# A change to a kernel

A Trainium2 kernel in Tile. Each change is traced through the code before it is run; then its result is given, and at the end why.

## The inputs

From the reference program:

~~~python
kernel_name = 'mk_xattn_ffn_d2_seqx_r8_9b742b'
~~~

The reference program's inputs, by name, type and shape:

~~~text
x: float32 [128, 64, 128]
ctx_1024: float32 [128, 64, 128]
mask_SxS2_ik0: int32 [64, 64]
mask_Bx1x1xS2_if1: int32 [128, 1, 1, 64]
L0_xattn_Wq: float32 [128, 128]
L0_xattn_bq: float32 [128]
L0_xattn_Wk: float32 [128, 128]
L0_xattn_bk: float32 [128]
L0_xattn_Wv: float32 [128, 128]
L0_xattn_bv: float32 [128]
L0_xattn_Wo: float32 [128, 128]
L0_xattn_bo: float32 [128]
L0_ffn_Wr: float32 [8, 128]
L0_ffn_Wqkv: float32 [8, 128, 384]
L0_ffn_Wo: float32 [8, 128, 128]
L1_xattn_sa_wq: float32 [128, 128]
L1_xattn_sa_bq: float32 [128]
L1_xattn_sa_wk: float32 [128, 128]
L1_xattn_sa_bk: float32 [128]
L1_xattn_sa_wv: float32 [128, 128]
L1_xattn_sa_bv: float32 [128]
L1_xattn_sa_wo: float32 [128, 128]
L1_xattn_sa_bo: float32 [128]
L1_xattn_ca_wq: float32 [128, 128]
L1_xattn_ca_bq: float32 [128]
L1_xattn_ca_wk: float32 [128, 128]
L1_xattn_ca_bk: float32 [128]
L1_xattn_ca_wv: float32 [128, 128]
L1_xattn_ca_bv: float32 [128]
L1_xattn_ca_wo: float32 [128, 128]
L1_xattn_ca_bo: float32 [128]
L1_xattn_ff_w1: float32 [128, 512]
L1_xattn_ff_b1: float32 [512]
L1_xattn_ff_w2: float32 [512, 128]
L1_xattn_ff_b2: float32 [128]
L1_xattn_g1: float32 [128]
L1_xattn_b1: float32 [128]
L1_xattn_g2: float32 [128]
L1_xattn_b2: float32 [128]
L1_xattn_g3: float32 [128]
L1_xattn_b3: float32 [128]
L1_ffn_router_w: float32 [16, 128]
L1_ffn_bias: float32 [16]
L1_ffn_gate_w: float32 [16, 128, 128]
L1_ffn_up_w: float32 [16, 128, 128]
L1_ffn_down_w: float32 [16, 128, 128]
L1_ffn_sh_gate_w: float32 [128, 256]
L1_ffn_sh_up_w: float32 [128, 256]
L1_ffn_sh_down_w: float32 [256, 128]
~~~

## The kernel

This version passes the check below. Parts that the changes do not touch are left out, as marked.

~~~python
import math
from contextlib import ExitStack, contextmanager
import numpy as np
import concourse.bass as bass
import concourse.tile as tile
from concourse import mybir
from concourse.masks import make_identity
from concourse._compat import with_exitstack
F32 = mybir.dt.float32
I32 = mybir.dt.int32
AF = mybir.ActivationFunctionType
ALU = mybir.AluOpType
AX = mybir.AxisListType
PSUM = bass.MemoryType.PSUM
DRAM = bass.MemoryType.DRAM
P = 128
S = 64
NB = 8
CH = NB * S
T = CH // P
NH = 16
HD = P // NH
NP = NH // 2
NR = 4
E0 = 8
KT = 8
ROT = 64
E1 = 16
NG, TKG, TOPK = 4, 2, 4
EPG = E1 // NG
NEG = -1.0e30
HUGE = 3.0e38
VECS = [
    "L0_xattn_bq", "L0_xattn_bk", "L0_xattn_bv",
# ... lines 35 to 38 left out
ROWS = [
    "L0_xattn_bo", "L1_xattn_sa_bo", "L1_xattn_ca_bo", "L1_xattn_ff_b2",
    "L1_xattn_g1", "L1_xattn_b1", "L1_xattn_g2", "L1_xattn_b2", "L1_xattn_g3", "L1_xattn_b3",
]
MATS = [
    "L0_xattn_Wq", "L0_xattn_Wk", "L0_xattn_Wv", "L0_xattn_Wo",
    "L1_xattn_sa_wq", "L1_xattn_sa_wk", "L1_xattn_sa_wv", "L1_xattn_sa_wo",
    "L1_xattn_ca_wq", "L1_xattn_ca_wk", "L1_xattn_ca_wv", "L1_xattn_ca_wo",
]
C_M4, C_BM, C_RK, C_COS, C_SIN, C_TRI, C_END = 0, 4, 132, 134, 198, 262, 518
def rearranged(a, pattern, **sizes):
    sides = []
    for side in pattern.split("->"):
        groups, inside = [], False
        for w in side.replace("(", " ( ").replace(")", " ) ").split():
            if w in "()":
                inside = w == "("
                groups += [[]] if inside else []
            elif inside:
                groups[-1].append(w)
            else:
                groups.append([w])
        sides.append(groups)
    left, right = sides
    for g, n in zip(left, a.shape):
        known = math.prod(sizes[w] for w in g if w in sizes)
        sizes.update({w: n // known for w in g if w not in sizes})
    names = [w for g in left for w in g]
    a = a.reshape([sizes[w] for w in names]).transpose([names.index(w) for g in right for w in g])
    return a.reshape([math.prod(sizes[w] for w in g) for g in right])
class Banks:
    def __init__(self, pool, slots):
        self.tile, self.slots = pool.tile, slots
class Buf:
    def __init__(self, pool, shape, name, tag, slots, dtype, real=None, turn=None):
        self.name, self.turn, self.line = name, turn, False
        self.pool, self.shape, self.tag, self.slots, self.dtype, self.real = pool, shape, tag, slots, dtype, real
        self.writers, self.readers, self.left, self.free_at, self.slot = [], [], 0, 0.0, None
class View:
    def __init__(self, buf, shadow, steps=()):
        self.buf, self.shadow, self.steps = buf, shadow, steps
    def __getitem__(self, k):
        return View(self.buf, self.shadow[k], self.steps + (("__getitem__", (k,), {}),))
    def rearrange(self, pattern, **kw):
        return View(self.buf, rearranged(self.shadow, pattern, **kw), self.steps + (("rearrange", (pattern,), kw),))
    def unsqueeze(self, i):
        return View(self.buf, np.expand_dims(self.shadow, i), self.steps + (("unsqueeze", (i,), {}),))
    def to_broadcast(self, shape):
        return View(self.buf, np.broadcast_to(self.shadow, shape), self.steps + (("to_broadcast", (shape,), {}),))
    def place(self):
        v = self.buf.real
        for name, args, kw in self.steps:
            v = getattr(v, name)(*args, **kw)
        return v
def elements(v):
    shape = v.shadow.shape if isinstance(v, View) else v.shape
    return math.prod(shape[1:])
def large(v):
    if isinstance(v, View):
        return not isinstance(v.buf.pool, Banks) and elements(v) > 1
    return hasattr(v, "shape") and elements(v) > 1
class Op:
    def __init__(self, n, engine, chunk):
        self.n, self.engine, self.chunk = n, engine, chunk
        self.calls, self.us, self.late, self.mode = [], 0.0, 0.1, None
        self.deps, self.then, self.waits, self.ready, self.start, self.end = set(), [], 0, 0.0, 0.0, 0.0
        self.bufs, self.news, self.line_up, self.done = [], [], [], False
class Plan:
    def __init__(self, tc, window, prompt=(), pace=0):
        self.prompt, self.pace = prompt, pace
        self.tc, self.nc, self.window = tc, tc.nc, window
        self.ops, self.chunk, self.group = [], 0, None
        self.tags, self.turns = {}, {}
        nc = tc.nc
        self.V, self.A, self.G, self.T, self.Y = (
            Recorder(self, e, n) for e, n in ((nc.vector, "V"), (nc.scalar, "A"), (nc.gpsimd, "G"), (nc.tensor, "T"), (nc.sync, "Y"))
        )
    def new(self, pool, shape, name, slots=None, dtype=F32, tag=None, in_turn=False):
        tag = name if tag is None else tag
        slots = pool.slots[tag] if isinstance(pool, Banks) else slots
        turn = None
        if in_turn:
            turn = self.turns.setdefault(tag, [0, 0])
            turn[0] += 1
            turn = (turn, turn[0])
        return View(Buf(pool, shape, name, tag, slots, dtype, turn=turn), np.broadcast_to(np.int8(0), shape))
    def held(self, tile):
        return View(Buf(None, list(tile.shape), None, None, 0, None, tile), np.broadcast_to(np.int8(0), list(tile.shape)))
    @contextmanager
    def one(self, us=None, line_up=()):
        self.group = []
        yield
        calls, self.group = self.group, None
        op = self._add(calls, us)
        op.line_up = [v.buf for v in line_up]
        for b in op.line_up:
            b.line = True
    def record(self, engine, eng, method, args, kw):
        call = (engine, eng, method, args, kw)
        if self.group is not None:
            self.group.append(call)
        else:
            self._add([call], None)
# ... lines 142 to 148 left out
        for engine, _, method, args, kw in calls:
# ... lines 150 to 180 left out
    def free_slots(self, b):
        return self.tags.setdefault((id(b.pool), b.tag), [0.0] * b.slots)
    def leaves(self, op, b):
        return all(
            all(d.done or b in d.bufs for d in x.deps) and all(min(self.free_slots(n)) < math.inf for n in x.news)
            for x in op.then if b in x.bufs
        )
    def run(self):
# ... lines 189 to 265 left out
        for op in order:
            for b in op.news:
                b.real = b.pool.tile(b.shape, b.dtype, name=b.name, tag=f"{b.tag}.{b.slot}", bufs=1)
# ... lines 269 to 274 left out
class Recorder:
    def __init__(self, plan, eng, name):
        self.plan, self.eng, self.name = plan, eng, name
    def __getattr__(self, method):
        return lambda *args, **kw: self.plan.record(self.name, self.eng, method, args, kw)
def duration(engine, method, out, args, kw):
    n = elements(out)
    if engine == "T":
# ... lines 283 to 286 left out
        one = max(0.00084 * n, 0.00087 * max(m, 64))
# ... lines 288 to 291 left out
    ins = [v for v in (*args[1:], *kw.values()) if hasattr(v, "shape") or isinstance(v, View)]
    n = max([n, *map(elements, ins)])
    if engine == "A":
        scaled = hasattr(kw.get("scale"), "shape") or isinstance(kw.get("scale"), View)
        return (0.35 if scaled else 0.06) + n * 0.00083, 0.2, None
    if engine == "V":
        return 0.06 + n / 960 + (0.12 if method == "tensor_scalar" and len(ins) == 3 and n > P else 0.0), 0.15, None
    if kw.get("op") == ALU.pow or ALU.pow in args:
        return 1.0, 0.1, None
    whole = [v for v in ins if isinstance(v, View) and not any(k[0] == "to_broadcast" for k in v.steps)]
    return 0.1 + n * (0.0023 if len(whole) > 1 and min(map(elements, whole)) == n else 0.0019), 0.1, None
@with_exitstack
def two_layers(ctx: ExitStack, tc: tile.TileContext, a: dict, out: bass.AP):
    nc = tc.nc
    n_seq = a["x"].shape[0]
    NCH = n_seq // NB
    const = ctx.enter_context(tc.tile_pool(name="const", bufs=1))
    kept = ctx.enter_context(tc.tile_pool(name="kept", bufs=1, space=DRAM))
    ident = const.tile([P, P], F32, name="ident")
    make_identity(nc, ident)
    cst = const.tile([P, C_END], F32, name="cst")
    nc.sync.dma_start(out=cst, in_=a["consts"])
    vec = const.tile([P, len(VECS) + 4], F32, name="vec")
    nc.sync.dma_start(out=vec, in_=a["vecs"])
    col = {n: vec[:, i : i + 1] for i, n in enumerate(VECS)}
    ff_b1 = [vec[:, len(VECS) + i : len(VECS) + i + 1] for i in range(4)]
    mats = const.tile([P, len(MATS), P], F32, name="mats")
    nc.scalar.dma_start(out=mats, in_=a["mats"].rearrange("m i o -> i m o"))
    mat = {n: mats[:, i, :] for i, n in enumerate(MATS)}
    rows_t = const.tile([P, len(ROWS), P], F32, name="rows_t")
    nc.scalar.dma_start(out=rows_t, in_=a["rows"].unsqueeze(0).to_broadcast([P, len(ROWS), P]))
    row = {n: rows_t[:, i, :] for i, n in enumerate(ROWS)}
    over_t = lambda r: r.unsqueeze(1).to_broadcast([P, T, P])
    ones = const.tile([P, S], F32, name="ones")
    nc.vector.memset(ones, 1.0)
    powers = const.tile([P, 4], F32, name="powers")
    for i, v in enumerate((-0.5, 0.5, 1.0e-5, -1.0)):
        nc.vector.memset(powers[:, i : i + 1], v)
    x_mid = [kept.tile([P, T, P], F32, name=f"xm{c}", tag=f"xm{c}") for c in range(NCH)]
    c_mid = [kept.tile([P, CH], F32, name=f"cm{c}", tag=f"cm{c}") for c in range(NCH)]
    def normed(pl, src, sb, affine=False, role="", n=3):
        V, A, G = pl.V, pl.A, pl.G
        st = pl.new(sb, [P, T, 6], "ln_st", 2, tag="ln_st" + role)
        mv = pl.new(sb, [P, T, 2], "ln_mv", 2, tag="ln_mv" + role)
        for t in range(T):
            V.bn_stats(st[:, t], src[:, t])
        for t in range(T):
            V.bn_aggr(mv[:, t], st[:, t])
        rs = pl.new(sb, [P, T], "ln_rs", 2, tag="ln_rs" + role)
        same = lambda i: powers[:, i : i + 1].to_broadcast([P, T])
        if affine:
            G.tensor_tensor(rs, mv[:, :, 1], same(1), ALU.pow)
            G.tensor_tensor(rs, rs, same(2), ALU.add)
            V.reciprocal(rs, rs)
        else:
            G.tensor_tensor(rs, mv[:, :, 1], same(2), ALU.add)
            G.tensor_tensor(rs, rs, same(0), ALU.pow)
        off = pl.new(sb, [P, T], "ln_off", 2, tag="ln_off" + role)
        G.tensor_tensor(off, mv[:, :, 0], rs, ALU.mult)
        G.tensor_tensor(off, off, same(3), ALU.mult)
        z = pl.new(sb, [P, T, P], "z", n, tag="z" + role)
        for t in range(T):
            A.activation(z[:, t], src[:, t], AF.Identity, bias=off[:, t : t + 1], scale=rs[:, t : t + 1])
        return z
    def turned(pl, src, sb, ps, tag, gamma=None, beta=None, dst=None, role="", n=2):
        p = pl.new(ps, [P, CH], "tr_ps", tag=tag)
        with pl.one():
            for t in range(T):
                pl.T.transpose(p[:, t * P : (t + 1) * P], src[:, t], ident)
        if dst is None:
            dst = pl.new(sb, [P, CH], "zT", n, tag="zT" + role)
        if gamma is None:
            pl.A.copy(dst, p)
        else:
            pl.V.tensor_scalar(dst, p, gamma, beta, ALU.mult, ALU.add)
        return dst
    V1 = HD + 1
    class Attention:
        def __init__(self, pl, pool, ps, n_v, n_kx, s, t, o="o"):
            one = pool("at1")
            self.pl, self.sb, self.ps, self.n_kx, self.s, self.t, self.o = pl, pool("at2"), ps, n_kx, s, t, o
            v_bd = [one.tile([P, NB, NP, 2 * V1], F32, name=f"v_bd{i}", tag=f"v_bd{i}") for i in range(n_v)]
# ... lines 374 to 379 left out
            for w in ("L0_xattn_", "L1_xattn_sa_", "L1_xattn_ca_"):
                self.bk[w] = one.tile([P, NR], F32, name=f"bk{len(self.bk)}", tag=f"bk{len(self.bk)}")
                nc.vector.tensor_scalar(self.bk[w], cst[:, C_M4 : C_M4 + NR], col[w + "bk"], None, ALU.mult)
            self.n = 0
        def run(self, c, zT, kvT, w, resid, dst, mask=None, role=""):
# ... lines 385 to 388 left out
            V, A, G, T_ = pl.V, pl.A, pl.G, pl.T
# ... lines 390 to 475 left out
    def biases(m, raw):
        nc.vector.tensor_copy(m, raw)
        nc.vector.tensor_scalar(m, m, 0.0, NEG, ALU.is_equal, ALU.mult)
    def query_key_mask(pool, src):
        raw = pool.tile([P, S], I32, name="qk_raw")
        for j in range(2):
            nc.sync.dma_start(out=raw[j * S : (j + 1) * S], in_=src)
        m = pool.tile([P, S], F32, name="qk_m")
        biases(m, raw)
        return lambda t: m.unsqueeze(1).unsqueeze(1).to_broadcast([P, 2, NR, S])
    def key_mask(pl, sb, c, src):
        raw = pl.new(sb, [P, T, S], "k_raw", 1, dtype=I32)
        two = src[c * NB : (c + 1) * NB].rearrange("(t j) k -> j t k", j=2)
        for j in range(2):
            pl.Y.dma_start(out=raw[j * S : (j + 1) * S], in_=two[j].unsqueeze(0).to_broadcast([S, T, S]))
        m = pl.new(sb, [P, T, S], "k_m", 2, in_turn=True)
        pl.V.tensor_copy(m, raw)
        pl.V.tensor_scalar(m, m, 0.0, NEG, ALU.is_equal, ALU.mult)
        return lambda t: m[:, t : t + 2].unsqueeze(2).to_broadcast([P, 2, NR, S])
    def routed_attention(x):
        NS = 2 * NB
        with ExitStack() as st:
            pool = lambda name, bufs=1, **kw: st.enter_context(tc.tile_pool(name=name, bufs=bufs, **kw))
            one, sb = pool("ra1"), pool("ra2")
            ps = banks(pool, a=4, b=4)
            pl = Plan(tc, 3)
            V, A, G, T_ = pl.V, pl.A, pl.G, pl.T
            wqkv = one.tile([P, E0, 3 * P], F32, name="wqkv")
            nc.sync.dma_start(out=wqkv, in_=a["L0_ffn_Wqkv"].rearrange("e i j -> i e j"))
            wo = one.tile([P, E0, P], F32, name="ra_wo")
            nc.scalar.dma_start(out=wo, in_=a["L0_ffn_Wo"].rearrange("e j i -> j e i"))
            wr = one.tile([P, 2 * P - E0], F32, name="wr")
            nc.vector.memset(wr, 0.0)
            nc.sync.dma_start(out=wr[:, P - E0 : P], in_=a["L0_ffn_WrT"])
            spread = one.tile([P, P, KT], F32, name="spread")
            nc.vector.tensor_copy(spread, ident.unsqueeze(2).to_broadcast([P, P, KT]))
            def route(g):
                z = [normed(pl, xs[2 * g + i], sb) for i in range(2)]
                zT = [turned(pl, t, sb, ps, "b") for t in z]
                psl = pl.new(ps, [P, S], "psl", tag="b")
                with pl.one():
                    for j in range(NS):
                        T_.matmul(
                            psl, lhsT=wr[:, P - E0 - E0 * j : 2 * P - E0 - E0 * j],
                            rhs=zT[j // NB][:, (j % NB) * S : (j % NB + 1) * S], start=j == 0, stop=j == NS - 1,
                        )
                rows = pl.new(sb, [P, 2, S], "rows", 2)
                sig = rows[:, 1, :]
                A.activation(sig, psl, AF.Sigmoid)
                top = pl.new(sb, [P, KT], "top", 1)
                V.max(out=top, in_=sig)
                left = pl.new(sb, [P, S], "left", 1)
                V.match_replace(out=left, in_to_replace=top, in_values=sig, imm_value=-1.0)
                taken = pl.new(sb, [P, S], "taken", 1)
                V.tensor_scalar(taken, left, 0.0, None, ALU.is_lt)
                cum = pl.new(sb, [P, S], "cum", 1)
                V.tensor_tensor_scan(cum, ones[:, :S], taken, 0.0, ALU.mult, ALU.add)
                V.tensor_tensor(rows[:, 0, :], cum, taken, ALU.mult)
                return z, rows
            def slots(t):
                return t.rearrange("p (e b r) -> p b e r", e=E0, b=NB)
            def natural(t):
                return t.rearrange("p (b e r) -> p b e r", e=E0, b=NB)
            xs = [pl.held(t) for t in x]
            na = lambda shape, name: pl.new(ps, shape, name, tag="a")
            nb = lambda shape, name: pl.new(ps, shape, name, tag="b")
            ns = lambda shape, name, n=2: pl.new(sb, shape, name, n)
            for c in range(NCH):
                pl.chunk = c
                if c % 2 == 0:
                    zs, rows = route(c // 2)
                z = zs[c % 2]
                psr = na([P, 4, 2, S], "psr")
                with pl.one():
                    for t in range(4):
                        at = (c % 2) * S + 16 * t
                        T_.matmul(
                            psr[:, t].rearrange("p u s -> p (u s)"),
                            lhsT=spread[:, at : at + 16, :].rearrange("p a r -> p (a r)"),
                            rhs=rows.rearrange("p u s -> p (u s)"), start=True, stop=True,
                        )
                hot = ns([P, 4, 2, S], "hot")
                for b2 in range(2):
                    V.tensor_scalar(
                        hot[:, :, b2, :], psr[:, :, 0, :], cst[:, C_RK + b2 : C_RK + b2 + 1], None, ALU.is_equal
                    )
                gated = ns([P, 4, 2, S], "gated")
                for b2 in range(2):
                    V.tensor_tensor(gated[:, :, b2, :], hot[:, :, b2, :], psr[:, :, 1, :], ALU.mult)
                psh = na([P, 4, P], "psh")
                with pl.one():
                    for t in range(4):
                        T_.transpose(psh[:, t], hot[:, t].rearrange("p u s -> p (u s)"), ident)
                hotT = ns([P, 4, P], "hotT")
                A.copy(hotT, psh)
                psg = na([P, CH], "psg")
                with pl.one():
                    for t in range(4):
                        T_.matmul(psg[:, t * P : (t + 1) * P], lhsT=z[:, t], rhs=hotT[:, t], start=True, stop=True)
                xg = ns([P, CH], "xg")
                V.tensor_copy(slots(xg), natural(psg))
                trig = []
                for name, at in (("cosg", C_COS), ("sing", C_SIN)):
                    pc = na([ROT, CH], f"ps_{name}")
                    T_.matmul(pc, lhsT=cst[:, at : at + ROT], rhs=hotT.rearrange("p t s -> p (t s)"), start=True, stop=True)
                    t = ns([ROT, CH], name)
                    V.tensor_copy(slots(t), natural(pc))
                    trig.append(t)
                rot = []
                for u in range(3):
                    p3 = na([P, CH], f"ps3{u}")
                    with pl.one():
                        for e in range(E0):
                            T_.matmul(
                                p3[:, e * S : (e + 1) * S], lhsT=wqkv[:, e, u * P : (u + 1) * P],
                                rhs=xg[:, e * S : (e + 1) * S], start=True, stop=True,
                            )
                    r = ns([P, CH], f"rot{u}")
                    if u == 2:
                        A.copy(r, p3)
                    else:
                        sw = ns([ROT, CH], f"sw{u}")
                        A.copy(sw[0 : ROT // 2], p3[ROT // 2 : ROT])
                        A.copy(sw[ROT // 2 : ROT], p3[0 : ROT // 2])
                        A.copy(r[ROT:P], p3[ROT:P])
                        V.tensor_tensor(r[0:ROT], trig[0], p3[0:ROT], ALU.mult)
                        G.tensor_tensor(sw, sw, trig[1], ALU.mult)
                        V.tensor_tensor(r[0:ROT], r[0:ROT], sw, ALU.add)
                    rot.append(r)
                pss, psv = nb([P, 4, P], "ra_pss"), nb([P, 4, P], "ra_psv")
                with pl.one():
                    for t in range(4):
                        cut = slice(t * P, (t + 1) * P)
                        T_.matmul(pss[:, t], lhsT=rot[0][:, cut], rhs=rot[1][:, cut], start=True, stop=True)
                with pl.one():
                    for t in range(4):
                        T_.transpose(psv[:, t], rot[2][:, t * P : (t + 1) * P], ident)
                v = ns([P, 4, P], "ra_v")
                A.copy(v, psv)
                sc = ns([P, 4, P], "sc")
                V.scalar_tensor_tensor(
                    sc, pss, 1.0 / math.sqrt(P), cst[:, C_BM : C_BM + P].unsqueeze(1).to_broadcast([P, 4, P]), ALU.mult, ALU.add
                )
                mx = ns([P, 4], "ra_mx")
                V.tensor_reduce(mx, sc, AX.X, ALU.max)
                G.tensor_tensor(sc, sc, mx.unsqueeze(2).to_broadcast([P, 4, P]), ALU.subtract)
                A.activation(sc, sc, AF.Exp)
                su = ns([P, 4], "ra_su")
                V.tensor_reduce(su, sc, AX.X, ALU.add)
                V.reciprocal(su, su)
                G.tensor_tensor(sc, sc, su.unsqueeze(2).to_broadcast([P, 4, P]), ALU.mult)
# ... lines 627 to 643 left out
                V.tensor_copy(natural(xp), slots(psp))
                psy = nb([P, 4, P], "psy")
                with pl.one():
                    for t in range(4):
                        T_.transpose(psy[:, t], xp[:, t * P : (t + 1) * P], ident)
                y = ns([P, 4, P], "y")
                A.copy(y, psy)
                psz = nb([P, T, P], "psz")
                with pl.one():
                    for t in range(4):
                        T_.matmul(
                            psz[:, t], lhsT=gated[:, t].rearrange("p u s -> p (u s)"), rhs=y[:, t], start=True, stop=True
                        )
                V.tensor_tensor(xs[c], xs[c], psz, ALU.add)
                pl.Y.dma_start(out=pl.held(x_mid[c]), in_=xs[c])
            pl.run()
    def second_layer():
        with ExitStack() as st:
            pool = lambda name, bufs=1, **kw: st.enter_context(tc.tile_pool(name=name, bufs=bufs, **kw))
            one, sb, dram = pool("la1"), pool("la2"), pool("la_d", space=DRAM)
            ps = banks(pool, a=4, m=3, y=1)
            pl = Plan(tc, 5, prompt="m", pace=25)
            decoder = decoder_block(pl, pool, one, sb, ps)
            experts = expert_layer(pl, one, sb, dram, ps)
            for c in range(NCH):
                pl.chunk = c
                x = pl.new(sb, [P, T, P], "x", 5)
                pl.Y.dma_start(out=x, in_=pl.held(x_mid[c]))
                cT = pl.new(sb, [P, CH], "cT", 3)
                pl.Y.dma_start(out=cT, in_=pl.held(c_mid[c]))
                decoder(c, x, cT)
                experts(c, x)
            pl.run()
    def decoder_block(pl, pool, one, sb, ps):
        w1 = one.tile([P, 4, P], F32, name="w1")
        nc.sync.dma_start(out=w1, in_=a["L1_xattn_ff_w1"].rearrange("i (f o) -> i f o", f=4))
        w2 = one.tile([P, 4, P], F32, name="w2")
        nc.scalar.dma_start(out=w2, in_=a["L1_xattn_ff_w2"].rearrange("(f i) o -> i f o", f=4))
        shift = one.tile([P, 2, P], F32, name="shift")
        nc.vector.tensor_tensor(shift[:, 0], row["L1_xattn_b1"], row["L1_xattn_ca_bo"], ALU.add)
        nc.vector.tensor_tensor(shift[:, 1], row["L1_xattn_b2"], row["L1_xattn_ff_b2"], ALU.add)
        qk = query_key_mask(one, a["mask_SxS2_ik0"])
        attend = Attention(pl, pool, ps, 2, 1, ("a",) * NR, "m", "a")
        def moved(zn, gamma, shift, role):
            r = pl.new(sb, [P, T, P], "r", 1, tag="r" + role)
            pl.G.tensor_tensor(r, zn, over_t(gamma), ALU.mult)
            pl.G.tensor_tensor(r, r, over_t(shift), ALU.add)
            return r
        def run(c, x, cT):
            z = normed(pl, x, sb, role="0", n=1)
            zT = turned(pl, z, sb, ps, "m", role="0", n=1)
            r = pl.new(sb, [P, T, P], "r", 2, tag="r0")
            pl.G.tensor_tensor(r, z, over_t(row["L1_xattn_sa_bo"]), ALU.add)
            attend.run(c, zT, zT, "L1_xattn_sa_", r, r, qk, "0")
            z = normed(pl, r, sb, affine=True, role="1", n=1)
            zT = turned(pl, z, sb, ps, "m", col["L1_xattn_g1"], col["L1_xattn_b1"], role="1", n=1)
            r = moved(z, row["L1_xattn_g1"], shift[:, 0], "1")
            km = key_mask(pl, sb, c, a["mask_Bx1x1xS2_if1"])
            attend.run(c, zT, cT, "L1_xattn_ca_", r, r, km, "1")
            z = normed(pl, r, sb, affine=True, role="2", n=1)
            zT = turned(pl, z, sb, ps, "m", col["L1_xattn_g2"], col["L1_xattn_b2"], role="2", n=1)
            r = moved(z, row["L1_xattn_g2"], shift[:, 1], "2")
            h = []
            for f in range(4):
                ph = pl.new(ps, [P, CH], "ph", tag="m")
                pl.T.matmul(ph, lhsT=w1[:, f], rhs=zT, start=True, stop=True)
                h.append(pl.new(sb, [P, CH], "h", 1, tag=f"h{f}"))
                pl.A.activation(h[f], ph, AF.Relu, bias=ff_b1[f])
            po = pl.new(ps, [P, T, P], "po", tag="m")
            with pl.one():
                for t in range(T):
                    for f in range(4):
                        pl.T.matmul(po[:, t], lhsT=h[f][:, t * P : (t + 1) * P], rhs=w2[:, f], start=f == 0, stop=f == 3)
            pl.V.tensor_tensor(r, r, po, ALU.add)
            r = moved(normed(pl, r, sb, affine=True, role="3", n=1), row["L1_xattn_g3"], row["L1_xattn_b3"], "3")
            pl.G.tensor_tensor(x, x, r, ALU.add)
        return run
    def expert_layer(pl, one, sb, dram, ps):
        wg = one.tile([P, E1 + 2, P], F32, name="wg")
        wu = one.tile([P, E1 + 2, P], F32, name="wu")
        wd = one.tile([P, E1 + 2, P], F32, name="wd")
# ... lines 725 to 730 left out
        rw = one.tile([P, E1], F32, name="rw")
        nc.sync.dma_start(out=rw, in_=a["L1_ffn_router_wT"])
        bias = one.tile([P, E1], F32, name="r_bias")
        nc.sync.dma_start(out=bias, in_=a["L1_ffn_bias"].unsqueeze(0).to_broadcast([P, E1]))
        tri = cst[:, C_TRI : C_TRI + E1 * E1].rearrange("p (i j) -> p i j", i=E1)
        V, A, G, T_ = pl.V, pl.A, pl.G, pl.T
        def rank(v, n, name):
            dims = [P, T, n, n]
            other, own = v.unsqueeze(2).to_broadcast(dims), v.unsqueeze(3).to_broadcast(dims)
            gt = pl.new(sb, dims, f"{name}_gt", 2)
            eq = pl.new(sb, dims, f"{name}_eq", 2)
            V.tensor_tensor(gt, other, own, ALU.is_gt)
            V.tensor_tensor(eq, other, own, ALU.is_equal)
            G.tensor_tensor(eq, eq, tri[:, :n, :n].unsqueeze(1).to_broadcast(dims), ALU.mult)
            V.tensor_tensor(gt, gt, eq, ALU.add)
            r = pl.new(sb, [P, T, n], f"{name}_r", 2)
            V.tensor_reduce(r, gt, AX.X, ALU.add)
            return r
        def route(z):
            psl = pl.new(ps, [P, T, E1], "r_psl", tag="m")
            with pl.one():
# ... lines 752 to 811 left out
        def run(c, x):
            zT = turned(pl, normed(pl, x, sb, role="4", n=1), sb, ps, "m", role="4")
            all_w = route(zT)
            py = pl.new(ps, [P, CH], "y")
            for e in range(E1 + 2):
                ph = pl.new(ps, [P, CH], "gate", tag="m")
                T_.matmul(ph, lhsT=wg[:, e], rhs=zT, start=True, stop=True)
                pu = pl.new(ps, [P, CH], "up", tag="m")
                T_.matmul(pu, lhsT=wu[:, e], rhs=zT, start=True, stop=True)
                g = pl.new(sb, [P, CH], "mo_g", 3, in_turn=True)
                A.activation(g, ph, AF.Silu)
                if e < E1:
                    G.tensor_tensor(g, g, all_w[e], ALU.mult)
                act = pl.new(sb, [P, CH], "mo_a", 3, in_turn=True)
                V.tensor_tensor(act, g, pu, ALU.mult)
                T_.matmul(py, lhsT=wd[:, e], rhs=act, start=e == 0, stop=e == E1 + 1)
            yT = pl.new(sb, [P, CH], "yT", 1)
            A.copy(yT, py)
            pt = pl.new(ps, [P, T, P], "pt", tag="m")
            with pl.one():
                for t in range(T):
                    T_.transpose(pt[:, t], yT[:, t * P : (t + 1) * P], ident)
            V.tensor_tensor(x, x, pt, ALU.add)
            pl.Y.dma_start(out=pl.held(tokens(out, c)), in_=x)
        return run
    def banks(pool, **slots):
        ps = pool("banks", space=PSUM)
        return Banks(ps, slots)
    def tokens(t, c):
        return t[c * NB : (c + 1) * NB].rearrange("(t u) s d -> (u s) t d", u=2)
    def cross_attention(x):
        with ExitStack() as st:
            pool = lambda name, bufs=1, **kw: st.enter_context(tc.tile_pool(name=name, bufs=bufs, **kw))
            sb = pool("xa2")
            ps = banks(pool, s0=1, s1=1, s2=1, s3=1, t=2, o=1, m=1)
            pl = Plan(tc, 4, prompt="m", pace=6)
            attend = Attention(pl, pool, ps, 3, 3, ("s0", "s1", "s2", "s3"), "t")
            xs = [pl.held(t) for t in x]
            for c in range(NCH):
                pl.chunk = c
                pl.Y.dma_start(out=xs[c], in_=tokens(a["x"], c))
                t = pl.new(sb, [P, T, P], "ld", 3)
                pl.Y.dma_start(out=t, in_=tokens(a["ctx_1024"], c))
                cT = pl.new(sb, [P, CH], "cT", 4)
                turned(pl, t, None, ps, "m", dst=cT)
                pl.Y.dma_start(out=pl.held(c_mid[c]), in_=cT)
                zT = turned(pl, normed(pl, xs[c], sb), sb, ps, "m")
                pl.G.tensor_tensor(xs[c], xs[c], over_t(row["L0_xattn_bo"]), ALU.add)
                attend.run(c, zT, cT, "L0_xattn_", xs[c], xs[c])
            pl.run()
    with tc.tile_pool(name="stream", bufs=1) as stream:
        x = [stream.tile([P, T, P], F32, name=f"x{c}", tag=f"x{c}") for c in range(NCH)]
        cross_attention(x)
        routed_attention(x)
    second_layer()
def _constants():
    import numpy as np
    c = np.zeros((P, C_END), np.float32)
    p = np.arange(P)
    c[p, C_M4 + p // HD % NR] = 1.0
    same = p[:, None] // KT == p[None, :] // KT
    c[:, C_BM : C_BM + P] = np.where(same & (p[:, None] >= p[None, :]), 0.0, -1.0e30)
    for b2 in range(2):
        c[:, C_RK + b2] = np.where(p // S == b2, p % KT + 1, -1)
    half = ROT // 2
    inv = (1.0 / np.float32(10000.0) ** (np.arange(half, dtype=np.float32) * np.float32(2.0) / np.float32(ROT))).astype(np.float32)
    ang = (p % S).astype(np.float32)[:, None] * inv[None, :]
    c[:, C_COS : C_COS + ROT] = np.tile(np.cos(ang), 2)
    c[:, C_SIN : C_SIN + ROT] = np.concatenate([-np.sin(ang), np.sin(ang)], 1)
    i = np.arange(E1)
    c[:, C_TRI:] = (i[None, :] < i[:, None]).astype(np.float32).reshape(-1)
    return c
def kernel(**inputs):
    import numpy as np
    import concourse.bacc as bacc
    from concourse.bass_utils import run_bass_kernel_spmd
    g = {n: np.asarray(v) for n, v in inputs.items()}
    n_seq = g["x"].shape[0]
    arrays = {
        "consts": _constants(),
        "vecs": np.stack([g[n] for n in VECS] + list(g["L1_xattn_ff_b1"].reshape(4, P)), 1),
        "rows": np.stack([g[n] for n in ROWS]),
        "mats": np.stack([g[n].T if n.startswith("L0") else g[n] for n in MATS]),
        "L0_ffn_WrT": g["L0_ffn_Wr"].T,
        "L1_ffn_router_wT": g["L1_ffn_router_w"].T,
        "mask_Bx1x1xS2_if1": g["mask_Bx1x1xS2_if1"].reshape(n_seq, S),
    }
    for n in (
        "x", "ctx_1024", "mask_SxS2_ik0", "L0_ffn_Wqkv", "L0_ffn_Wo", "L1_xattn_ff_w1", "L1_xattn_ff_w2",
        "L1_ffn_bias", "L1_ffn_gate_w", "L1_ffn_up_w", "L1_ffn_down_w", "L1_ffn_sh_gate_w", "L1_ffn_sh_up_w", "L1_ffn_sh_down_w",
    ):
        arrays[n] = g[n]
    arrays = {f"in_{n}": np.ascontiguousarray(v) for n, v in arrays.items()}
    nc = bacc.Bacc("TRN2", target_bir_lowering=False, num_devices=1)
    aps = {
        n[3:]: nc.dram_tensor(n, v.shape, mybir.dt.from_np(v.dtype), kind="ExternalInput").ap() for n, v in arrays.items()
    }
    out = nc.dram_tensor("out_0", (n_seq, S, P), F32, kind="ExternalOutput").ap()
    with tile.TileContext(nc) as tc:
        two_layers(tc, aps, out)
    r = run_bass_kernel_spmd(nc, [arrays], core_ids=[0])
    return r.results[0]["out_0"]
~~~

## The check

Each version is built for the chip and then run in the instruction-level simulator with its race detector on. The run must end, and the outputs must be finite and agree with the reference within bounds. A version can fail by a data race, a semaphore race, a deadlock, NaN or inf, wrong values, a read of memory that it has not written, or a refusal by the build. The simulator fills memory that was never written with NaN and refuses most reads of bytes that still belong to an earlier tile. Tile gives a tile its slot at its first write; tiles of one tag take their slots in the order in which the code first writes them, while other ready work may be reordered; a deadlock over slots is found when the kernel is built.

## Change 1, to the kernel above

~~~diff
--- before.py
+++ after.py
@@ -28,6 +28,7 @@
 E1 = 16
 NG, TKG, TOPK = 4, 2, 4
 EPG = E1 // NG
+PACE1 = 25
 NEG = -1.0e30
 HUGE = 3.0e38
 VECS = [
@@ -45,7 +46,7 @@
     "L1_xattn_sa_wq", "L1_xattn_sa_wk", "L1_xattn_sa_wv", "L1_xattn_sa_wo",
     "L1_xattn_ca_wq", "L1_xattn_ca_wk", "L1_xattn_ca_wv", "L1_xattn_ca_wo",
 ]
-C_M4, C_BM, C_RK, C_COS, C_SIN, C_TRI, C_END = 0, 4, 132, 134, 198, 262, 518
+C_M4, C_BM, C_RK, C_COS, C_SIN, C_TRI, C_R8, C_END = 0, 4, 132, 134, 198, 262, 518, 526
 def rearranged(a, pattern, **sizes):
     sides = []
     for side in pattern.split("->"):
@@ -303,8 +304,7 @@
 @with_exitstack
 def two_layers(ctx: ExitStack, tc: tile.TileContext, a: dict, out: bass.AP):
     nc = tc.nc
-    n_seq = a["x"].shape[0]
-    NCH = n_seq // NB
+    NCH = a["x"].shape[0]
     const = ctx.enter_context(tc.tile_pool(name="const", bufs=1))
     kept = ctx.enter_context(tc.tile_pool(name="kept", bufs=1, space=DRAM))
     ident = const.tile([P, P], F32, name="ident")
@@ -328,7 +328,6 @@
     for i, v in enumerate((-0.5, 0.5, 1.0e-5, -1.0)):
         nc.vector.memset(powers[:, i : i + 1], v)
     x_mid = [kept.tile([P, T, P], F32, name=f"xm{c}", tag=f"xm{c}") for c in range(NCH)]
-    c_mid = [kept.tile([P, CH], F32, name=f"cm{c}", tag=f"cm{c}") for c in range(NCH)]
     def normed(pl, src, sb, affine=False, role="", n=3):
         V, A, G = pl.V, pl.A, pl.G
         st = pl.new(sb, [P, T, 6], "ln_st", 2, tag="ln_st" + role)
@@ -492,68 +491,86 @@
         pl.V.tensor_copy(m, raw)
         pl.V.tensor_scalar(m, m, 0.0, NEG, ALU.is_equal, ALU.mult)
         return lambda t: m[:, t : t + 2].unsqueeze(2).to_broadcast([P, 2, NR, S])
-    def routed_attention(x):
-        NS = 2 * NB
+    def first_layer():
         with ExitStack() as st:
             pool = lambda name, bufs=1, **kw: st.enter_context(tc.tile_pool(name=name, bufs=bufs, **kw))
-            one, sb = pool("ra1"), pool("ra2")
-            ps = banks(pool, a=4, b=4)
-            pl = Plan(tc, 3)
-            V, A, G, T_ = pl.V, pl.A, pl.G, pl.T
-            wqkv = one.tile([P, E0, 3 * P], F32, name="wqkv")
-            nc.sync.dma_start(out=wqkv, in_=a["L0_ffn_Wqkv"].rearrange("e i j -> i e j"))
-            wo = one.tile([P, E0, P], F32, name="ra_wo")
-            nc.scalar.dma_start(out=wo, in_=a["L0_ffn_Wo"].rearrange("e j i -> j e i"))
-            wr = one.tile([P, 2 * P - E0], F32, name="wr")
-            nc.vector.memset(wr, 0.0)
-            nc.sync.dma_start(out=wr[:, P - E0 : P], in_=a["L0_ffn_WrT"])
-            spread = one.tile([P, P, KT], F32, name="spread")
-            nc.vector.tensor_copy(spread, ident.unsqueeze(2).to_broadcast([P, P, KT]))
-            def route(g):
-                z = [normed(pl, xs[2 * g + i], sb) for i in range(2)]
-                zT = [turned(pl, t, sb, ps, "b") for t in z]
-                psl = pl.new(ps, [P, S], "psl", tag="b")
-                with pl.one():
-                    for j in range(NS):
-                        T_.matmul(
-                            psl, lhsT=wr[:, P - E0 - E0 * j : 2 * P - E0 - E0 * j],
-                            rhs=zT[j // NB][:, (j % NB) * S : (j % NB + 1) * S], start=j == 0, stop=j == NS - 1,
-                        )
-                rows = pl.new(sb, [P, 2, S], "rows", 2)
-                sig = rows[:, 1, :]
-                A.activation(sig, psl, AF.Sigmoid)
-                top = pl.new(sb, [P, KT], "top", 1)
-                V.max(out=top, in_=sig)
-                left = pl.new(sb, [P, S], "left", 1)
-                V.match_replace(out=left, in_to_replace=top, in_values=sig, imm_value=-1.0)
-                taken = pl.new(sb, [P, S], "taken", 1)
-                V.tensor_scalar(taken, left, 0.0, None, ALU.is_lt)
-                cum = pl.new(sb, [P, S], "cum", 1)
-                V.tensor_tensor_scan(cum, ones[:, :S], taken, 0.0, ALU.mult, ALU.add)
-                V.tensor_tensor(rows[:, 0, :], cum, taken, ALU.mult)
-                return z, rows
-            def slots(t):
-                return t.rearrange("p (e b r) -> p b e r", e=E0, b=NB)
-            def natural(t):
-                return t.rearrange("p (b e r) -> p b e r", e=E0, b=NB)
-            xs = [pl.held(t) for t in x]
-            na = lambda shape, name: pl.new(ps, shape, name, tag="a")
-            nb = lambda shape, name: pl.new(ps, shape, name, tag="b")
-            ns = lambda shape, name, n=2: pl.new(sb, shape, name, n)
+            one, sb = pool("fl1"), pool("fl2")
+            ps = banks(pool, a=4, m=4)
+            pl = Plan(tc, 4, prompt="m", pace=PACE1)
+            attend = Attention(pl, pool, ps, 2, 2, ("a",) * NR, "m", "a")
+            routed = routed_attention(pl, one, sb, ps, pool("fl_d", space=DRAM))
+            xs = []
             for c in range(NCH):
                 pl.chunk = c
-                if c % 2 == 0:
-                    zs, rows = route(c // 2)
-                z = zs[c % 2]
-                psr = na([P, 4, 2, S], "psr")
-                with pl.one():
-                    for t in range(4):
-                        at = (c % 2) * S + 16 * t
-                        T_.matmul(
-                            psr[:, t].rearrange("p u s -> p (u s)"),
-                            lhsT=spread[:, at : at + 16, :].rearrange("p a r -> p (a r)"),
-                            rhs=rows.rearrange("p u s -> p (u s)"), start=True, stop=True,
-                        )
+                xs.append(pl.new(sb, [P, T, P], "x", 6))
+                pl.Y.dma_start(out=xs[c], in_=a["x"][c])
+                cT = pl.new(sb, [P, CH], "cT", 3)
+                pl.Y.dma_start(out=cT, in_=a["ctxT"][c])
+                zT = turned(pl, normed(pl, xs[c], sb, n=2), sb, ps, "m")
+                pl.G.tensor_tensor(xs[c], xs[c], over_t(row["L0_xattn_bo"]), ALU.add)
+                attend.run(c, zT, cT, "L0_xattn_", xs[c], xs[c])
+                if c % 2:
+                    routed(c - 1, xs[c - 1 :])
+            pl.run()
+    def routed_attention(pl, one, sb, ps, dram):
+        NS = 2 * NB
+        V, A, G, T_ = pl.V, pl.A, pl.G, pl.T
+        wqkv = one.tile([P, E0, 3 * P], F32, name="wqkv")
+        nc.sync.dma_start(out=wqkv, in_=a["L0_ffn_Wqkv"].rearrange("e i j -> i e j"))
+        wo = one.tile([P, E0, P], F32, name="ra_wo")
+        nc.scalar.dma_start(out=wo, in_=a["L0_ffn_Wo"].rearrange("e j i -> j e i"))
+        wr = one.tile([P, 2 * P - E0], F32, name="wr")
+        nc.vector.memset(wr, 0.0)
+        nc.sync.dma_start(out=wr[:, P - E0 : P], in_=a["L0_ffn_WrT"])
+        hotTs = [one.tile([P, 4, 2, E0, KT], F32, name=f"hotT{i}") for i in range(2)]
+        for t in hotTs:
+            nc.gpsimd.memset(t, 0.0)
+        hotTs = [pl.held(t) for t in hotTs]
+        def route(xs):
+            z = [normed(pl, x, sb, role="r", n=3) for x in xs]
+            zT = [turned(pl, t, sb, ps, "m", role="r") for t in z]
+            psl = pl.new(ps, [P, S], "psl", tag="m")
+            with pl.one():
+                for j in range(NS):
+                    T_.matmul(
+                        psl, lhsT=wr[:, P - E0 - E0 * j : 2 * P - E0 - E0 * j],
+                        rhs=zT[j // NB][:, (j % NB) * S : (j % NB + 1) * S], start=j == 0, stop=j == NS - 1,
+                    )
+            rows = pl.new(sb, [P, 2, S], "rows", 2)
+            sig = rows[:, 1, :]
+            A.activation(sig, psl, AF.Sigmoid)
+            top = pl.new(sb, [P, KT], "top", 1)
+            V.max(out=top, in_=sig)
+            left = pl.new(sb, [P, S], "left", 1)
+            V.match_replace(out=left, in_to_replace=top, in_values=sig, imm_value=-1.0)
+            taken = pl.new(sb, [P, S], "taken", 1)
+            V.tensor_scalar(taken, left, 0.0, None, ALU.is_lt)
+            cum = pl.new(sb, [P, S], "cum", 1)
+            V.tensor_tensor_scan(cum, ones[:, :S], taken, 0.0, ALU.mult, ALU.add)
+            V.tensor_tensor(rows[:, 0, :], cum, taken, ALU.mult)
+            flat = pl.new(dram, [P, 2 * S], "rows_d", 2)
+            pl.Y.dma_start(out=flat, in_=rows.rearrange("p u s -> p (u s)"))
+            psT = pl.new(ps, [S, P], "rankT_ps", tag="m")
+            T_.transpose(psT, rows[:, 0, :], ident)
+            rankT = pl.new(sb, [P, NB, E0], "rankT", 2)
+            for b2 in range(2):
+                A.copy(rankT[b2 * S : (b2 + 1) * S], psT.rearrange("s (t u e) -> u s t e", u=2, e=E0)[b2])
+            return z, flat, rankT
+        def slots(t):
+            return t.rearrange("p (e b r) -> p b e r", e=E0, b=NB)
+        def natural(t):
+            return t.rearrange("p (b e r) -> p b e r", e=E0, b=NB)
+        na = lambda shape, name: pl.new(ps, shape, name, tag="m")
+        nb = lambda shape, name: pl.new(ps, shape, name, tag="m")
+        ns = lambda shape, name, n=2: pl.new(sb, shape, name, n)
+        def run(c, xs):
+            zs, flat, rankT = route(xs)
+            for i, (x, z) in enumerate(zip(xs, zs)):
+                psr = ns([P, 4, 2, S], "psr")
+                of = flat[i * S : (i + 1) * S].rearrange("(t a) (u s) -> a t u s", t=4, u=2)
+                for r in range(KT):
+                    pl.Y.dma_start(out=psr[r:P:KT], in_=of)
+                pl.Y.dma_start(out=pl.held(x_mid[i]).rearrange("p t f -> p (t f)"), in_=psr.rearrange("p t u s -> p (t u s)"))
                 hot = ns([P, 4, 2, S], "hot")
                 for b2 in range(2):
                     V.tensor_scalar(
@@ -562,27 +579,26 @@
                 gated = ns([P, 4, 2, S], "gated")
                 for b2 in range(2):
                     V.tensor_tensor(gated[:, :, b2, :], hot[:, :, b2, :], psr[:, :, 1, :], ALU.mult)
-                psh = na([P, 4, P], "psh")
-                with pl.one():
-                    for t in range(4):
-                        T_.transpose(psh[:, t], hot[:, t].rearrange("p u s -> p (u s)"), ident)
-                hotT = ns([P, 4, P], "hotT")
-                A.copy(hotT, psh)
+                hotT = hotTs[i]
+                for b2 in range(2):
+                    half = slice(b2 * S, (b2 + 1) * S)
+                    dims = [S, 4, E0, KT]
+                    V.tensor_tensor(
+                        hotT[half, :, b2], rankT[half, 4 * i : 4 * i + 4].unsqueeze(3).to_broadcast(dims),
+                        cst[half, C_R8 : C_R8 + KT].unsqueeze(1).unsqueeze(1).to_broadcast(dims), ALU.is_equal,
+                    )
                 psg = na([P, CH], "psg")
                 with pl.one():
                     for t in range(4):
-                        T_.matmul(psg[:, t * P : (t + 1) * P], lhsT=z[:, t], rhs=hotT[:, t], start=True, stop=True)
+                        T_.matmul(psg[:, t * P : (t + 1) * P], lhsT=z[:, t], rhs=hotT[:, t].rearrange("p u e r -> p (u e r)"), start=True, stop=True)
                 xg = ns([P, CH], "xg")
                 V.tensor_copy(slots(xg), natural(psg))
-                trig = []
-                for name, at in (("cosg", C_COS), ("sing", C_SIN)):
-                    pc = na([ROT, CH], f"ps_{name}")
-                    T_.matmul(pc, lhsT=cst[:, at : at + ROT], rhs=hotT.rearrange("p t s -> p (t s)"), start=True, stop=True)
-                    t = ns([ROT, CH], name)
-                    V.tensor_copy(slots(t), natural(pc))
-                    trig.append(t)
+                pc = na([P, CH], "ps_trig")
+                T_.matmul(pc, lhsT=cst[:, C_COS : C_COS + 2 * ROT], rhs=hotT.rearrange("p t u e r -> p (t u e r)"), start=True, stop=True)
+                trig = ns([P, CH], "trig")
+                V.tensor_copy(slots(trig), natural(pc))
                 rot = []
-                for u in range(3):
+                for u in range(2):
                     p3 = na([P, CH], f"ps3{u}")
                     with pl.one():
                         for e in range(E0):
@@ -591,16 +607,13 @@
                                 rhs=xg[:, e * S : (e + 1) * S], start=True, stop=True,
                             )
                     r = ns([P, CH], f"rot{u}")
-                    if u == 2:
-                        A.copy(r, p3)
-                    else:
-                        sw = ns([ROT, CH], f"sw{u}")
-                        A.copy(sw[0 : ROT // 2], p3[ROT // 2 : ROT])
-                        A.copy(sw[ROT // 2 : ROT], p3[0 : ROT // 2])
-                        A.copy(r[ROT:P], p3[ROT:P])
-                        V.tensor_tensor(r[0:ROT], trig[0], p3[0:ROT], ALU.mult)
-                        G.tensor_tensor(sw, sw, trig[1], ALU.mult)
-                        V.tensor_tensor(r[0:ROT], r[0:ROT], sw, ALU.add)
+                    sw = ns([P, CH], f"sw{u}")
+                    A.copy(sw[ROT : ROT + ROT // 2], p3[ROT // 2 : ROT])
+                    A.copy(sw[ROT + ROT // 2 : 2 * ROT], p3[0 : ROT // 2])
+                    A.copy(r[ROT:P], p3[ROT:P])
+                    V.tensor_tensor(r[0:ROT], trig[0:ROT], p3[0:ROT], ALU.mult)
+                    G.tensor_tensor(sw[0:ROT], sw[ROT:P], trig[ROT:P], ALU.mult)
+                    V.tensor_tensor(r[0:ROT], r[0:ROT], sw[0:ROT], ALU.add)
                     rot.append(r)
                 pss, psv = nb([P, 4, P], "ra_pss"), nb([P, 4, P], "ra_psv")
                 with pl.one():
@@ -608,8 +621,11 @@
                         cut = slice(t * P, (t + 1) * P)
                         T_.matmul(pss[:, t], lhsT=rot[0][:, cut], rhs=rot[1][:, cut], start=True, stop=True)
                 with pl.one():
-                    for t in range(4):
-                        T_.transpose(psv[:, t], rot[2][:, t * P : (t + 1) * P], ident)
+                    for e in range(E0):
+                        T_.matmul(
+                            psv[e % 2 * S : (e % 2 + 1) * S, e // 2], lhsT=xg[:, e * S : (e + 1) * S],
+                            rhs=wqkv[:, e, 2 * P :], start=True, stop=True,
+                        )
                 v = ns([P, 4, P], "ra_v")
                 A.copy(v, psv)
                 sc = ns([P, 4, P], "sc")
@@ -654,9 +670,9 @@
                         T_.matmul(
                             psz[:, t], lhsT=gated[:, t].rearrange("p u s -> p (u s)"), rhs=y[:, t], start=True, stop=True
                         )
-                V.tensor_tensor(xs[c], xs[c], psz, ALU.add)
-                pl.Y.dma_start(out=pl.held(x_mid[c]), in_=xs[c])
-            pl.run()
+                V.tensor_tensor(x, x, psz, ALU.add)
+                pl.Y.dma_start(out=pl.held(x_mid[c]), in_=x)
+        return run
     def second_layer():
         with ExitStack() as st:
             pool = lambda name, bufs=1, **kw: st.enter_context(tc.tile_pool(name=name, bufs=bufs, **kw))
@@ -670,7 +686,7 @@
                 x = pl.new(sb, [P, T, P], "x", 5)
                 pl.Y.dma_start(out=x, in_=pl.held(x_mid[c]))
                 cT = pl.new(sb, [P, CH], "cT", 3)
-                pl.Y.dma_start(out=cT, in_=pl.held(c_mid[c]))
+                pl.Y.dma_start(out=cT, in_=a["ctxT"][c])
                 decoder(c, x, cT)
                 experts(c, x)
             pl.run()
@@ -832,37 +848,12 @@
                 for t in range(T):
                     T_.transpose(pt[:, t], yT[:, t * P : (t + 1) * P], ident)
             V.tensor_tensor(x, x, pt, ALU.add)
-            pl.Y.dma_start(out=pl.held(tokens(out, c)), in_=x)
+            pl.Y.dma_start(out=pl.held(out[c]), in_=x)
         return run
     def banks(pool, **slots):
         ps = pool("banks", space=PSUM)
         return Banks(ps, slots)
-    def tokens(t, c):
-        return t[c * NB : (c + 1) * NB].rearrange("(t u) s d -> (u s) t d", u=2)
-    def cross_attention(x):
-        with ExitStack() as st:
-            pool = lambda name, bufs=1, **kw: st.enter_context(tc.tile_pool(name=name, bufs=bufs, **kw))
-            sb = pool("xa2")
-            ps = banks(pool, s0=1, s1=1, s2=1, s3=1, t=2, o=1, m=1)
-            pl = Plan(tc, 4, prompt="m", pace=6)
-            attend = Attention(pl, pool, ps, 3, 3, ("s0", "s1", "s2", "s3"), "t")
-            xs = [pl.held(t) for t in x]
-            for c in range(NCH):
-                pl.chunk = c
-                pl.Y.dma_start(out=xs[c], in_=tokens(a["x"], c))
-                t = pl.new(sb, [P, T, P], "ld", 3)
-                pl.Y.dma_start(out=t, in_=tokens(a["ctx_1024"], c))
-                cT = pl.new(sb, [P, CH], "cT", 4)
-                turned(pl, t, None, ps, "m", dst=cT)
-                pl.Y.dma_start(out=pl.held(c_mid[c]), in_=cT)
-                zT = turned(pl, normed(pl, xs[c], sb), sb, ps, "m")
-                pl.G.tensor_tensor(xs[c], xs[c], over_t(row["L0_xattn_bo"]), ALU.add)
-                attend.run(c, zT, cT, "L0_xattn_", xs[c], xs[c])
-            pl.run()
-    with tc.tile_pool(name="stream", bufs=1) as stream:
-        x = [stream.tile([P, T, P], F32, name=f"x{c}", tag=f"x{c}") for c in range(NCH)]
-        cross_attention(x)
-        routed_attention(x)
+    first_layer()
     second_layer()
 def _constants():
     import numpy as np
@@ -879,7 +870,8 @@
     c[:, C_COS : C_COS + ROT] = np.tile(np.cos(ang), 2)
     c[:, C_SIN : C_SIN + ROT] = np.concatenate([-np.sin(ang), np.sin(ang)], 1)
     i = np.arange(E1)
-    c[:, C_TRI:] = (i[None, :] < i[:, None]).astype(np.float32).reshape(-1)
+    c[:, C_R8:] = np.arange(1, KT + 1)
+    c[:, C_TRI:C_R8] = (i[None, :] < i[:, None]).astype(np.float32).reshape(-1)
     return c
 def kernel(**inputs):
     import numpy as np
@@ -887,6 +879,8 @@
     from concourse.bass_utils import run_bass_kernel_spmd
     g = {n: np.asarray(v) for n, v in inputs.items()}
     n_seq = g["x"].shape[0]
+    def in_tiles(t):
+        return t.reshape(n_seq // NB, T, P, P).transpose(0, 2, 1, 3)
     arrays = {
         "consts": _constants(),
         "vecs": np.stack([g[n] for n in VECS] + list(g["L1_xattn_ff_b1"].reshape(4, P)), 1),
@@ -894,10 +888,12 @@
         "mats": np.stack([g[n].T if n.startswith("L0") else g[n] for n in MATS]),
         "L0_ffn_WrT": g["L0_ffn_Wr"].T,
         "L1_ffn_router_wT": g["L1_ffn_router_w"].T,
+        "x": in_tiles(g["x"]),
+        "ctxT": g["ctx_1024"].reshape(n_seq // NB, CH, P).transpose(0, 2, 1),
         "mask_Bx1x1xS2_if1": g["mask_Bx1x1xS2_if1"].reshape(n_seq, S),
     }
     for n in (
-        "x", "ctx_1024", "mask_SxS2_ik0", "L0_ffn_Wqkv", "L0_ffn_Wo", "L1_xattn_ff_w1", "L1_xattn_ff_w2",
+        "mask_SxS2_ik0", "L0_ffn_Wqkv", "L0_ffn_Wo", "L1_xattn_ff_w1", "L1_xattn_ff_w2",
         "L1_ffn_bias", "L1_ffn_gate_w", "L1_ffn_up_w", "L1_ffn_down_w", "L1_ffn_sh_gate_w", "L1_ffn_sh_up_w", "L1_ffn_sh_down_w",
     ):
         arrays[n] = g[n]
@@ -906,8 +902,8 @@
     aps = {
         n[3:]: nc.dram_tensor(n, v.shape, mybir.dt.from_np(v.dtype), kind="ExternalInput").ap() for n, v in arrays.items()
     }
-    out = nc.dram_tensor("out_0", (n_seq, S, P), F32, kind="ExternalOutput").ap()
+    out = nc.dram_tensor("out_0", (n_seq // NB, P, T, P), F32, kind="ExternalOutput").ap()
     with tile.TileContext(nc) as tc:
         two_layers(tc, aps, out)
     r = run_bass_kernel_spmd(nc, [arrays], core_ids=[0])
-    return r.results[0]["out_0"]
+    return r.results[0]["out_0"].transpose(0, 2, 1, 3).reshape(n_seq, S, P)
~~~

### Trace

1. Hunks, in order.
 - `PACE1 = 25`: a new constant.
 - `C_R8 = 518`, `C_END = 526`: the `cst` tile grows by 8 columns.
 - `NCH = a["x"].shape[0]`: the chunk count now comes from a retiled input.
 - `c_mid` removed.
 - `first_layer` replaces the two phase functions: PSUM tags a=4, m=4; `x` in 6 slots; `cT` from `a["ctxT"][c]`; `routed(c - 1, xs[c - 1 :])` on odd c.
 - `routed_attention`: pools passed in, two held `hotTs`, DRAM tile `rows_d`, PSUM `rankT_ps`, `rankT`, and `psr` in SBUF filled by DMA and also copied to `x_mid[i]`.
 - `hotT` by comparison, fused `trig`, `sw` over 128 partitions, `psv` by direct matmul.
 - Final store `pl.held(x_mid[c])` in the loop over `i`.
 - Second layer: `cT` from `ctxT`; the output goes to `out[c]`.
 - Constants, host arrays and output layout follow.

2. Constants. `c[:, C_R8:] = np.arange(1, KT + 1)` fills columns 518..525 with 1..8. `c[:, C_TRI:C_R8]` has 256 columns, which equals E1*E1. `C_COS : C_COS + 2 * ROT` covers 134..261, which is cos then sin. Consistent.

3. Host layouts. `in_tiles` reshapes to (n_seq/8, 4, 128, 128) and transposes to (c, p, t, d), where p = (u s). That is the old `tokens` view. `ctxT` is (c, 128, 512), features by tokens, which is what `turned` used to write to `c_mid`. The output inverse `transpose(0, 2, 1, 3)` matches. `a["x"].shape[0]` is therefore n_seq/8, the old `NCH`. `key_mask` still slices by `c * NB` on an (n_seq, S) array, so its indices hold.

4. PSUM. Tags a=4 and m=4 take 8 banks of 2 KiB. The shapes `[P, CH]` and `[P, 4, P]` are 512 fp32, one bank each; `psT` is 128 columns. It fits. How `Attention` uses "a" and "m" is partly left out.

5. `psr`. Does the DMA reproduce the old spread matmul? The old one put row `(c % 2) * S + 16 * t + a` on partition a*8 + r. Now `flat[i * S : (i + 1) * S]` gives 64 rows, viewed as a=16, t=4, u=2, s=64; `psr[r:P:KT]` names 16 partitions r, r+8, ..., r+120. Both sides are [16, 4, 2, 64]. For r=0, 3 and 7, partition 8a+r gets row 16t+a, so r=0..7 fills all 128 partitions. The DRAM tile `flat` is written from `rows` by the preceding `pl.Y.dma_start` and is a pool tile, so Tile orders the read after that write on its semaphore. Same values as before.

6. `rankT`. `psT` is [64, 128] with column j*8+e for j = 0..15, j = 2t+u. `[b2]` gives [64, 8, 8], matching `rankT[b2 * S : ...]`. Chunk i uses t = 4i..4i+3. ScalarE reads PSUM and writes SBUF, which the Trainium skill's PSUM page allows. Both partition halves are written before `hotT` reads them.

7. `hotT`. For b2=0, partitions 0..63 and u=0 get `rank == r+1`; for b2=1, partitions 64..127 and u=1. The opposite halves remain zero from `nc.gpsimd.memset(t, 0.0)`, and no later write touches them. Column order (u e r) equals the old partition order a*8+r, a = u*8+e. Both inputs of each `tensor_tensor` start on one quadrant (0 or 64), so the VectorE page's different-quadrant case does not arise. This one closes.

8. `trig`, `sw`, `psv`. `trig` rows 0..63 are cos, 64..127 sin. `sw[64:96]` takes p3[32:64], `sw[96:128]` takes p3[0:32], then GpSimd multiplies two SBUF operands that both start at 64 into `sw[0:ROT]`; no PSUM operand is involved. `psv[e % 2 * S : ..., e // 2]` has M=64 at partition 0 or 64, N=128, K=128. Each group is a single matmul with start and stop set, so a bit clear by a neighbour cannot lose a partial sum. Token e*64+k lands at tile e//2, partition (e%2)*64+k, as the transpose of `rot[2]` did.

9. `xs`. At c=1 the list has two entries and `xs[0:]` is both; at c=3, `xs[2:]` is chunks 2 and 3. `zip(xs, zs)` gives two trips. Each pair is updated by `V.tensor_tensor(x, x, psz, ALU.add)` on its own tile.

10. Stores to `x_mid`. The call is `routed(c - 1, xs[c - 1 :])`, so inside `run(c, xs)` c is the even chunk. The loop is `for i, (x, z) in enumerate(zip(xs, zs))`, and the last line is `pl.Y.dma_start(out=pl.held(x_mid[c]), in_=x)`. Does c move with i? No printed line in the loop assigns c, and the loop header binds only i, x and z. Lines 627 to 643 are left out and not touched by the diff; there c was the outer chunk index before.
 - Pair 0: i=0 stores chunk 0 to `x_mid[0]`; i=1 stores chunk 1 to `x_mid[0]`.
 - Pair 2: both store to `x_mid[2]`.
 - Last pair: both store to `x_mid[NCH-2]`.
 No residual is ever stored to an odd entry.

11. The other writer: `pl.Y.dma_start(out=pl.held(x_mid[i]).rearrange("p t f -> p (t f)"), in_=psr.rearrange(...))`. i is 0 or 1, so it puts a gate/rank table over `x_mid[0]` and `x_mid[1]` in every pair. Thus `x_mid[1]` holds only `psr`, and `x_mid[0]` may finish as `psr` of the last pair. `x_mid[3]`, `x_mid[5]`, ... have no writer at all.

12. Readers: `second_layer` runs `pl.Y.dma_start(out=x, in_=pl.held(x_mid[c]))` for every c in `range(NCH)`. At c=1 it loads `psr`. At c=3 it loads a DRAM tile of `kept` that nothing wrote. Is NCH above 3? The `"x", 6` slots, `Plan(tc, 5, ...)` and the pairing suggest several pairs. With NCH=2 the outcome would be finite wrong values instead.

13. Weighing. The missing odd stores are certain on every schedule. With four or more chunks, the read of `x_mid[3]` is of a tile without any first write, so it has no contents and the fault is a read of memory never written; left to the simulator, it would surface as NaN. Wrong values in chunks 0 and 1 come behind it, being seen only in the final comparison. The forecast is a failure by an unwritten read, with wrong values as the alternative should NCH be 2.

Verdict before the run: it reads memory that it has not written, or goes out of bounds (chance of passing: 3 in 100).

### Result

The version produced NaN or inf.

~~~text
NonfiniteError: xm3_83 has 65536 nan elements, 100%
~~~

## Trying a fix

Steps 10 to 12 found it: `xm3_83` is the tile of `x_mid[3]`, which no store names; its 65536 elements are 128*4*128, all the NaN fill. Besides `c + i` in the final store, the `psr` copy of step 11 must go, since later pairs would overwrite chunks 0 and 1.

~~~diff
--- before.py
+++ after.py
@@ -571,5 +571,4 @@
                 for r in range(KT):
                     pl.Y.dma_start(out=psr[r:P:KT], in_=of)
-                pl.Y.dma_start(out=pl.held(x_mid[i]).rearrange("p t f -> p (t f)"), in_=psr.rearrange("p t u s -> p (t u s)"))
                 hot = ns([P, 4, 2, S], "hot")
                 for b2 in range(2):
@@ -672,5 +671,5 @@
                         )
                 V.tensor_tensor(x, x, psz, ALU.add)
-                pl.Y.dma_start(out=pl.held(x_mid[c]), in_=x)
+                pl.Y.dma_start(out=pl.held(x_mid[c + i]), in_=x)
         return run
     def second_layer():
~~~

For even c and i of 0 or 1, `c + i` names every chunk once, and each `x_mid` tile then has one writer, holding its own residual. `psr` still feeds `hot` and `gated`. No tile or slot is added. The remaining risk is a value fault in the routed path that the NaN hid, or a use of `c` in lines 627 to 643; the printed layouts agree, so a pass is likely. Chance of passing: 88 in 100.

The patched version passed the check.

The pass confirms that, with both edits in, every `x_mid` entry gets its own chunk's residual and that no value fault lay hidden behind the NaN; the patched version was not run on a chip. It cures the fault, adds no order and gives up only the `psr` copy, which nothing printed reads as a table. The two edits were not tried apart, so the need for the deletion rests on the code.

## Why change 1 failed

The deciding rule is that a DRAM tile holds only what some store names: the second layer's load brings no contents of its own. It comes from the check's text, by which memory never written is NaN, and from the code's indices. Before the change the store to `x_mid[c]` was safe because `c` stepped through every chunk in the loop that held it.

A chip would be harmed too: the second layer would read whatever the unwritten entries held, and chunks that share an even entry would lose one residual (not run).

The trace in hindsight. The forecast of a failure was right and so was its cause, but the verdict's class, an unwritten read, is not the class reported, which is NaN or inf. Step 10 decided it, and step 12 found the reader. The result settles step 12's doubt: there are at least four chunks, where that step had guessed from the slot counts. Step 13's "Wrong values in chunks 0 and 1" is too short: by step 10's own count chunks 2 and 3 share `x_mid[2]`, so with the stores in code order chunk 2 is wrong too, and so is every later even chunk. Steps 4 and 10 touch left-out lines and said so. The second fault, in step 11, is absent from the patched version.

To carry over. When a change moves a per-chunk body into a helper that loops over a pair, check every index that still uses the outer counter, and confirm that each DRAM entry the next layer reads has a writer, and that no other store overwrites it before it is read.
